# A change to a kernel

A Trainium2 kernel in Tile for eight cores. Each change is traced through the code before it is run; then its result is given, and at the end why.

## The inputs

From the reference program:

~~~python
kernel_name = 'mk_xattn_ffn_d1_seqx_r4_51124d'
~~~

The reference program's inputs, by name, type and shape, before any split over the cores:

~~~text
x: bfloat16 [2, 1024, 256]
ctx_1024: bfloat16 [2, 77, 256]
L0_xattn_Wq: bfloat16 [256, 256]
L0_xattn_Wkv: bfloat16 [32, 256]
L0_xattn_Wc: bfloat16 [256, 256]
L0_ffn_w1: bfloat16 [8, 1024, 256]
L0_ffn_w2: bfloat16 [8, 256, 512]
L0_ffn_router_w: bfloat16 [8, 256]
~~~

## The kernel

This version passes the check below.

~~~python
import math
import concourse.bass as bass
from concourse import mybir
from concourse.libnrt import PhysicalAddress, get_dma_mask_from_physical, logical_to_physical_core_id
BF = mybir.dt.bfloat16
F32 = mybir.dt.float32
ALU = mybir.AluOpType
ACTF = mybir.ActivationFunctionType
AX = mybir.AxisListType
ENG = mybir.EngineType
NK = 77
C = 96
CAP = C
HB = [(0, 6), (6, 6), (12, 4)]
def input_shard_spec():
    return {
        "x": ("core_a", ("core_b", "hbm"), None),
        "ctx_1024": ("core_a", None, None),
        "L0_ffn_w1": (("core_a", "core_b", "hbm"), None, None),
        "L0_ffn_w2": (("core_a", "core_b", "hbm"), None, None),
    }
def kernel(tc, ins, outs):
    with (
        tc.sbuf_pool(name="sb", bufs=1) as sb,
        tc.psum_pool(name="ps", bufs=3) as ps,
        tc.psum_pool(name="ps2", bufs=4) as ps2,
        tc.psum_pool(name="ps1", bufs=1) as ps1,
        tc.manual_schedule(engines={ENG.PE, ENG.Activation, ENG.DVE, ENG.Pool, ENG.SP}),
    ):
        body(tc, ins, outs, sb, ps, ps2, ps1)
def body(tc, ins, outs, sb, ps, ps2, ps1):
    nc = tc.nc
    x, ctx = ins["x"], ins["ctx_1024"]
    Wq, Wkv, Wc = ins["L0_xattn_Wq"], ins["L0_xattn_Wkv"], ins["L0_xattn_Wc"]
    w1, w2, rw = ins["L0_ffn_w1"], ins["L0_ffn_w2"], ins["L0_ffn_router_w"]
    out = outs[0]
    groups = [list(range(8))]
    PE, ACT, DVE, POOL, SP = nc.tensor, nc.scalar, nc.vector, nc.gpsimd, nc.sync
    def pa(shape, dt=F32):
        return ps.tile(shape, dt, name="pa", tag="pa")
    def pb(shape, dt=F32):
        return ps2.tile(shape, dt, name="pb", tag="pb")
    def tl(name, shape, dt=BF, **kw):
        return sb.tile(shape, dt, name=name, **kw)
    wq_sb = tl("wq_sb", [128, 2, 256])
    SP.dma_start(out=wq_sb[:], in_=Wq[:, :].rearrange("(k p) d -> p k d", p=128))
    ctx_sb = tl("ctx_sb", [NK, 256])
    ACT.dma_start(out=ctx_sb[:], in_=ctx[0])
    xo_sb = tl("xo_sb", [128, 2, 256])
    SP.dma_start(out=xo_sb[:], in_=x[0].rearrange("(p n) d -> p n d", p=128))
    wkv_sb = tl("wkv_sb", [32, 256])
    SP.dma_start(out=wkv_sb[:], in_=Wkv[:, :])
    w1_sb = tl("w1_sb", [128, 2, 4, 256])
    SP.dma_start(out=w1_sb[:], in_=w1[0].rearrange("(g p n) d -> p g n d", g=2, p=128))
    w2_sb = tl("w2_sb", [128, 2, 512])
    SP.dma_start(out=w2_sb[:], in_=w2[0].rearrange("(k p) i -> p k i", p=128))
    wc_sb = tl("wc_sb", [128, 2, 256])
    SP.dma_start(out=wc_sb[:], in_=Wc[:, :].rearrange("(k p) d -> p k d", p=128))
    rw_sb = tl("rw_sb", [8, 256])
    SP.dma_start(out=rw_sb[:], in_=rw[:, :])
    ones_bf = tl("ones_bf", [128, 128])
    DVE.memset(ones_bf[:], 1.0)
    nones = tl("nones", [128, 1])
    DVE.memset(nones[:], -1.0)
    warm = tl("warm", [128, 1], F32)
    DVE.memset(warm[:], 0.0)
    ACT.activation(warm[:], warm[:], ACTF.Exp)
    inve = tl("inve", [128, 2, 8], F32)
    DVE.memset(inve[:], math.exp(-1.0))
    nhalf = tl("nhalf", [128, 2], F32)
    DVE.memset(nhalf[:], -0.5)
    ident = tl("ident", [128, 128])
    rep = tl("rep", [NK, 3, NK])
    ismall = tl("ismall", [NK, NK])
    POOL.affine_select(out=ident[:], in_=ones_bf[:], compare_op=ALU.is_equal, fill=0.0, base=0,
                       pattern=[[-1, 128]], channel_multiplier=1)
    hmask = tl("hmask", [96, 6, NK])
    POOL.affine_select(out=hmask[:], in_=ones_bf[:96, 0:1].unsqueeze(2).broadcast_to([96, 6, NK]),
                       compare_op=ALU.is_ge, fill=0.0, base=0, pattern=[[-16, 6], [0, NK]], channel_multiplier=1)
    POOL.affine_select(out=hmask[:], in_=hmask[:], compare_op=ALU.is_ge, fill=0.0, base=15,
                       pattern=[[16, 6], [0, NK]], channel_multiplier=-1)
    kbd = tl("kbd", [103, 6, NK])
    POOL.affine_select(out=kbd[96:103], in_=nones[96:103].unsqueeze(2).broadcast_to([7, 6, NK]),
                       compare_op=ALU.is_equal, fill=0.0, base=-1, pattern=[[-1, 6], [0, NK]], channel_multiplier=1)
    kbdf = kbd[:].rearrange("p a b -> p (a b)")
    pid = DVE.partition_id()
    mst = tl("mst", [128, 2, 3, 104])
    DVE.memset(mst[:], 0.0)
    DVE.memset(mst[:, :, :, 96:97], 1.0)
    qa = tl("qa", [103, 3, 256])
    repf = rep[:].rearrange("p a b -> p (a b)")
    fill_ps = ps1.tile([128, 512], F32, name="fill", tag="px")
    def fill(n, cols=512, bank=None):
        t = bank([128, 512]) if bank else fill_ps
        for _ in range(n):
            PE.matmul(t[:, :cols], ones_bf[:], ones_bf[:].unsqueeze(1).broadcast_to([128, 4, 128])[:, :cols // 128],
                      start=True, stop=True)
    allr = tl("allr", [128, 8, 2, 256])
    wloc = tl("wloc", [NK, 1], F32)
    wall8 = tl("wall8", [NK, 8], F32)
    wp = [tl(f"wp{q}", [128, 6, 128]) for q in range(4)]
    wall = [tl(f"wall{q}", [128, 8, 768]) for q in range(4)]
    with tc.collective(replica_groups=groups, shared_outs=[w[:] for w in wall] + [allr[:], wall8[:]], sems=9) as cc:
        wqj = tl("wqj", [128, 2, 256])
        wqm = tl("wqm", [128, 2], F32)
        ACT.activation(wqj[:, 1], wq_sb[:, 1], ACTF.Copy, scale=-1.0 / 256, accum_out=wqm[:, 1:2])
        fill(5)
        t = pa([128, 2, 128], BF)
        for k in range(2):
            PE.transpose(t[:, k, 0:NK], ctx_sb[:, 128 * k:128 * k + 128], ident[:NK, :NK])
        ctxT = tl("ctxT", [128, 2, NK])
        ACT.copy(ctxT[:], t[:, :, 0:NK])
        DVE.tensor_scalar(out=wqj[:, 0], in0=wq_sb[:, 0], scalar1=-1.0 / 256, scalar2=None, op0=ALU.mult,
                          op1=ALU.add, accum_out=wqm[:, 0:1])
        wqc = tl("wqc", [128, 2, 256])
        for k in range(2):
            DVE.tensor_scalar(out=wqc[:, k], in0=wq_sb[:, k], scalar1=wqm[:, k:k + 1], scalar2=None, op0=ALU.add)
        w2v = w2_sb[:].rearrange("p k (i q) -> p k q i", q=4)
        def weights_t(q, bank=None, parts=(0, 1, 2)):
            t = bank if parts[0] == 2 else (bank or pa)([128, 6, 128], BF)
            for g in parts:
                for k in range(2):
                    src = w1_sb[:, g, q, 128 * k:128 * k + 128] if g < 2 else w2v[:, k, q, :]
                    PE.transpose(t[:, 2 * g + k, :], src, ident[:])
            return t
        def weights_b(q):
            cc.remote_dma_broadcast_einops(wall[q][:], wp[q][:].rearrange("p a b -> p (a b)"),
                                           remote_sem=cc.sems[q], repeat="R p f -> S p R f")
        xoT = tl("xoT", [128, 2, 256])
        def own_t(i):
            t = pa([128, 2, 128], BF)
            for k in range(2):
                PE.transpose(t[:, k], xo_sb[:, i, 128 * k:128 * k + 128], ident[:])
            ACT.copy(xoT[:, :, 128 * i:128 * i + 128], t[:])
        st1 = tl("st1", [128, 2, 6], F32)
        mv1 = tl("mv1", [128, 2, 2], F32)
        ve1 = tl("ve1", [128, 2], F32)
        rs1 = tl("rs1", [128, 2], F32)
        xn = tl("xn", [128, 2, 256])
        xnT = tl("xnT", [128, 2, 256])
        def variance(i):
            DVE.tensor_scalar(out=ve1[:, i:i + 1], in0=mv1[:, i, 1:2], scalar1=1e-5, scalar2=None, op0=ALU.add)
            POOL.tensor_tensor(out=rs1[:, i:i + 1], in0=ve1[:, i:i + 1], in1=nhalf[:, 0:1], op=ALU.pow)
        POOL.tensor_scalar(out=ismall[:], in0=ident[:NK, :NK], scalar1=1.0 / 1024, scalar2=None, op0=ALU.mult)
        hm2 = tl("hm2", [116, 2, 2, 17])
        for z, s, b0, cm in ((0, 0, 76, -1), (0, 1, -77, 1), (1, 0, 38, -1), (1, 1, -39, 1)):
            POOL.affine_select(out=hm2[:, z, s], in_=ones_bf[:116, 0:17], compare_op=ALU.is_ge, fill=0.0, base=b0,
                               pattern=[[0, 17]], channel_multiplier=cm)
        wqT = tl("wqT", [128, 2, 288])
        POOL.memset(wqT[:, :, 256:288], 0.0)
        fill(1, 256)
        own_t(0)
        m = pb([128, 2, NK])
        for db in range(2):
            for k in range(2):
                PE.matmul(m[:, db, :], wqc[:, k, 128 * db:128 * db + 128], ctxT[:, k, :], start=k == 0, stop=k == 1)
        own_t(1)
        t2 = pa([128, 2, 256], BF)
        def wq_t(db):
            for k in range(2):
                PE.transpose(t2[:, db, 128 * k:128 * k + 128], wq_sb[:, k, 128 * db:128 * db + 128], ident[:])
        kq = tl("kq", [128, 2, NK])
        DVE.bn_stats(out=st1[:, 0], in_=xo_sb[:, 0])
        DVE.bn_aggr(out=mv1[:, 0], in_=st1[:, 0])
        variance(0)
        DVE.tensor_copy(kq[:], m[:])
        DVE.bn_stats(out=st1[:, 1], in_=xo_sb[:, 1])
        wq_t(0)
        fill(1, 128)
        sc = [pb([128, NK]), pb([128, NK])]
        for i in range(2):
            for k in range(2):
                PE.matmul(sc[i][:], xoT[:, k, 128 * i:128 * i + 128], kq[:, k, :], start=k == 0, stop=k == 1)
        t = pa([128, 2, 32], BF)
        for k in range(2):
            PE.transpose(t[:, k, :], wkv_sb[:, 128 * k:128 * k + 128], ident[:32, :32])
        wq_t(1)
        wkvT = tl("wkvT", [128, 2, 32])
        wkrep = tl("wkrep", [128, 2, 6, 16])
        ACT.copy(wkrep[:], t[:, :, 0:16].unsqueeze(2).broadcast_to([128, 2, 6, 16]))
        ACT.copy(wqT[:, :, 0:256], t2[:])
        smx = tl("smx", [128, 2], F32)
        eq = tl("eq", [128, 2, NK])
        ties = tl("ties", [128, 2], F32)
        rtb = tl("rtb", [128, 2])
        for i in range(2):
            DVE.tensor_reduce(out=smx[:, i:i + 1], in_=sc[i][:], axis=AX.X, op=ALU.max)
            if i == 0:
                DVE.bn_aggr(out=mv1[:, 1], in_=st1[:, 1])
        for i in range(2):
            DVE.tensor_scalar(out=eq[:, i], in0=sc[i][:], scalar1=smx[:, i:i + 1], scalar2=None, op0=ALU.is_equal,
                              op1=ALU.add, accum_out=ties[:, i:i + 1])
        variance(1)
        with nc.allow_low_precision(reason="reciprocals of small counts"):
            DVE.reciprocal(rtb[:], ties[:])
        fill(1, 256)
        mk = pb([96, NK])
        for k in range(2):
            PE.matmul(mk[:], wkrep[:, k].rearrange("p a b -> p (a b)"), ctxT[:, k, :], start=k == 0, stop=k == 1)
        ksb = tl("ksb", [96, NK])
        ACT.copy(ksb[:], mk[:])
        ACT.copy(wkvT[:], t[:])
        def normed(i):
            DVE.tensor_scalar(out=xn[:, i], in0=xo_sb[:, i], scalar1=mv1[:, i, 0:1], scalar2=rs1[:, i:i + 1],
                              op0=ALU.subtract, op1=ALU.mult)
        normed(0)
        def normed_t(i):
            t = pa([128, 2, 128], BF)
            for k in range(2):
                PE.transpose(t[:, k, :], xn[:, i, 128 * k:128 * k + 128], ident[:])
            ACT.copy(xnT[:, :, 128 * i:128 * i + 128], t[:])
        def queries(i):
            tt = slice(128 * i, 128 * i + 128)
            m = pa([96, 3, 128])
            for b in range(3):
                for k in range(2):
                    PE.matmul(m[:, b], wqT[:, k, 96 * b:96 * b + 96], xnT[:, k, tt], start=k == 0, stop=k == 1)
            return m
        def q_store(i, m):
            tt = slice(128 * i, 128 * i + 128)
            ACT.copy(qa[0:96, 0, tt], m[:, 0])
            ACT.copy(qa[0:96, 1:3, tt], m[:, 1:3])
        w0t = weights_t(0, lambda shape, dt: ps1.tile(shape, dt, name="w0t", tag="px"), (0, 1))
        ACT.copy(wp[0][:, 0:4], w0t[:, 0:4])
        mw = pb([NK, 1])
        for i in range(2):
            PE.matmul(mw[:], eq[:, i], rtb[:, i:i + 1], start=i == 0, stop=i == 1)
        DVE.tensor_copy(wloc[:], mw[:])
        normed(1)
        cc.remote_dma_broadcast_einops(wall8[:], wloc[:], remote_sem=cc.sems[6], repeat="R p f -> S p (R f)")
        POOL.tensor_tensor(out=kbd[0:96], in0=ksb[:].unsqueeze(1).broadcast_to([96, 6, NK]), in1=hmask[:], op=ALU.mult)
        cc.wait_inc(cc.sems[6], 16, acquire=[wall8[:]])
        normed_t(0)
        weights_t(0, w0t, (2,))
        ACT.copy(wp[0][:, 4:6], w0t[:, 4:6])
        weights_b(0)
        normed_t(1)
        rwm = tl("rwm", [8, 1], F32)
        rwj = tl("rwj", [8, 256])
        rwc = tl("rwc", [8, 256], F32)
        rwhl = tl("rwhl", [8, 2, 256])
        DVE.tensor_scalar(out=rwj[:], in0=rw_sb[:], scalar1=-1.0 / 256, scalar2=None, op0=ALU.mult, op1=ALU.add,
                          accum_out=rwm[:])
        wk = tl("wk", [NK, 1], F32)
        dmask = tl("dmask", [NK, NK])
        v17 = tl("v17", [NK, 17])
        vbd = tl("vbd", [116, 2, 2, 17])
        off = (pid // 4) * 4
        DVE.tensor_reduce(out=wk[:], in_=wall8[:, bass.ds(off, 4)], axis=AX.X, op=ALU.add)
        DVE.tensor_scalar(out=dmask[:], in0=ismall[:], scalar1=wk[:], scalar2=-1e30, op0=ALU.is_gt, op1=ALU.mult)
        mv = pb([NK, 16])
        for k in range(2):
            PE.matmul(mv[:], ctxT[:, k, :], wkvT[:, k, 16:32], start=k == 0, stop=k == 1)
        DVE.tensor_scalar(out=v17[:, 0:16], in0=mv[:], scalar1=wk[:], scalar2=None, op0=ALU.mult)
        DVE.tensor_copy(v17[:, 16:17], wk[:])
        q0 = queries(0)
        q_store(0, q0)
        fill_ps = ps1.tile([128, 512], F32, name="fill", tag="px")
        POOL.memset(qa[96:97, :, 128:256], 1.0)
        POOL.tensor_scalar(out=rwc[:], in0=rw_sb[:], scalar1=rwm[:], scalar2=None, op0=ALU.add)
        POOL.tensor_copy(rwhl[:, 0], rwc[:])
        POOL.tensor_tensor(out=rwhl[:, 1], in0=rwc[:], in1=rwhl[:, 0], op=ALU.subtract)
        utri = tl("utri", [128, 128])
        POOL.affine_select(out=utri[:], in_=ones_bf[:], compare_op=ALU.is_gt, fill=0.0, base=0,
                           pattern=[[1, 128]], channel_multiplier=-1)
        iota = tl("iota", [128, 8, C])
        POOL.iota(iota[:], pattern=[[0, 8], [1, C]], base=1, channel_multiplier=0,
                  allow_small_or_imprecise_dtypes=True)
        w1t = weights_t(1)
        pT = tl("pT", [116, 2, 11, 128])
        rm = {}
        def rowmax_mm(i, b):
            nh = HB[b][1]
            if i:
                rm[i, b] = pb([128, 6, NK])
            mm = rm[i, b][:, 0:nh].rearrange("p a b -> p (a b)")
            if i:
                PE.matmul(mm, qa[0:97, b, 128:256], kbdf[0:97, 0:NK * nh], start=True, stop=True)
            else:
                PE.matmul(mm, qa[0:96, b, 0:128], kbdf[0:96, 0:NK * nh], start=False, stop=True)
        def rowmax_mask(b):
            nh = HB[b][1]
            rm[0, b] = pb([128, 6, NK])
            PE.matmul(rm[0, b][:, 0:nh], ones_bf[:NK, :], dmask[:].unsqueeze(1).broadcast_to([NK, nh, NK]),
                      start=True, stop=False)
        def rowmax(i, b):
            nh = HB[b][1]
            DVE.tensor_reduce(out=mst[:, i, b, 97:97 + nh], in_=rm[i, b][:, 0:nh], axis=AX.X, op=ALU.max)
        def rowmax_t(i, b0, n, copy):
            t = pa([103, 3, 128], BF)
            for b in range(b0, b0 + n):
                PE.transpose(t[:, b, :], mst[:, i, b, 0:103], ident[:])
            copy(qa[96:103, b0:b0 + n, 128 * i:128 * i + 128], t[96:103, b0:b0 + n])
        def chunk(s, i, b, col):
            PE.matmul(s, kbdf[:, col:col + 116], qa[:, b, 128 * i:128 * i + 128], start=True, stop=True)
        def probs(i, z):
            s = (pb if (z + i) % 2 else pa)([116, 4, 128])
            if z < 2:
                for tr in range(4):
                    chunk(s[:, tr], i, tr // 2, 231 * (tr % 2) + 115 * z)
                ACT.activation(pT[:, i, 4 * z:4 * z + 4], s[:], ACTF.Exp, scale=0.25)
            else:
                for c, col in enumerate((0, 115, 192)):
                    chunk(s[:, c], i, 2, col)
                ACT.activation(pT[:, i, 8:11], s[:, 0:3], ACTF.Exp, scale=0.25)
        rowmax_mask(0)
        rowmax_mm(0, 0)
        rowmax_mask(1)
        t = pb([128, NK])
        PE.matmul(t[:], ones_bf[:NK, :], dmask[:], start=True, stop=True)
        ACT.copy(wp[1][:], w1t[:])
        weights_b(1)
        ACT.copy(kbd[96:97], t[96:97].unsqueeze(1).broadcast_to([1, 6, NK]))
        rowmax_mm(0, 1)
        rowmax(0, 0)
        q1 = queries(1)
        q_store(1, q1)
        ACT.copy(rep[:], ident[:NK, :NK].unsqueeze(1).broadcast_to([NK, 3, NK]))
        rowmax_mask(2)
        rowmax_mm(0, 2)
        rowmax(0, 1)
        rowmax(0, 2)
        rowmax_mm(1, 0)
        rowmax(1, 0)
        rowmax_t(0, 0, 2, ACT.copy)
        rowmax_mm(1, 1)
        rowmax(1, 1)
        rowmax_t(0, 2, 1, ACT.copy)
        rowmax_mm(1, 2)
        rowmax(1, 2)
        probs(0, 0)
        probs(0, 1)
        rowmax_t(1, 0, 2, DVE.tensor_copy)
        probs(0, 2)
        rowmax_t(1, 2, 1, DVE.tensor_copy)
        vr = pb([128, 2, 17])
        PE.matmul(vr[:115, 0], repf[:, 0:115], v17[:], start=True, stop=True)
        PE.matmul(vr[:116, 1], repf[:, 115:231], v17[:], start=True, stop=True)
        for z, n in ((0, 115), (1, 116)):
            DVE.tensor_tensor(out=vbd[:n, z], in0=vr[:n, z].unsqueeze(1).broadcast_to([n, 2, 17]),
                              in1=hm2[:n, z], op=ALU.mult)
        probs(1, 0)
        probs(1, 1)
        probs(1, 2)
        px = [None, None]
        x2 = tl("x2", [128, 2, 256], F32)
        o_sb = tl("o_sb", [128, 2, 16, 16])
        oT = tl("oT", [128, 2, 256])
        xb = tl("xb", [128, 2, 256])
        srt = tl("srt", [128, 2, 8], F32)
        msk = tl("msk", [128, 2, 8])
        gs = tl("gs", [128, 2, 8], F32)
        ge = tl("ge", [128, 2, 8], F32)
        gsum = tl("gsum", [128, 2], F32)
        rgs = tl("rgs", [128, 2], F32)
        cw = tl("cw", [128, 2, 8, 8])
        ohw = tl("ohw", [128, 2, 6, 128])
        cnt = tl("cnt", [1, 1], mybir.dt.int32)
        pos = tl("pos", [128, 2, 8, 8])
        oh = tl("oh", [128, 2, 8, C])
        st2 = tl("st2", [128, 2, 6], F32)
        mv2 = tl("mv2", [128, 2, 2], F32)
        ve2 = tl("ve2", [128, 2], F32)
        rs2 = tl("rs2", [128, 2], F32)
        nb2 = tl("nb2", [128, 2], F32)
        def attn_pv(i):
            m = pb([128, 16, 17])
            first = True
            for z, n in ((0, 115), (1, 116)):
                for tr in range(5):
                    c = (4 * z + tr) if tr < 4 else 8 + z
                    if z == 0:
                        PE.matmul(m[:, 3 * tr:3 * tr + 2], pT[:n, i, c], vbd[:n, z], start=first, stop=False)
                        first = False
                    else:
                        for s in range(2):
                            PE.matmul(m[:, 3 * tr + 1 + s], pT[:n, i, c], vbd[:n, z, s], start=False, stop=False)
            PE.matmul(m[:, 15], pT[:116, i, 10], vbd[:116, 1, 1], start=False, stop=True)
            return m
        def attn_norm(i, m):
            rd = tl("rd", [128, 16, 1], F32, bufs=2)
            DVE.reciprocal(rd[:], m[:, :, 16:17])
            DVE.tensor_tensor(out=o_sb[:, i], in0=m[:, :, 0:16], in1=rd[:].broadcast_to([128, 16, 16]), op=ALU.mult)
        def attn_t(i, copy):
            t = pb([128, 2, 128], BF)
            for k in range(2):
                PE.transpose(t[:, k, :], o_sb[:, i, 8 * k:8 * k + 8].rearrange("p a b -> p (a b)"), ident[:])
            copy(oT[:, :, 128 * i:128 * i + 128], t[:])
        def router_mm(i):
            tt = slice(128 * i, 128 * i + 128)
            g = pb([128, 8])
            for k in range(2):
                for z in range(2):
                    PE.matmul(g[:], xoT[:, k, tt], rwT[:, k, z], start=k == 0 and z == 0, stop=False)
            for k in range(2):
                for z in range(2):
                    PE.matmul(g[:], oT[:, k, tt], gw[:, k, z], start=False, stop=k == 1 and z == 1)
            return g
        def residual(i):
            px[i] = ps1.tile([128, 256], F32, name="px", tag="px") if i == 0 else pb([128, 256])
            PE.matmul(px[i][:], ident[:], xo_sb[:, i], start=True, stop=False)
        def projected(i):
            for k in range(2):
                PE.matmul(px[i][:], oT[:, k, 128 * i:128 * i + 128], wcT[:, k, :], start=False, stop=k == 1)
        def maxes(i, g):
            DVE.max(out=srt[:, i], in_=g[:])
        def selected(i, g):
            DVE.tensor_scalar(out=msk[:, i], in0=g[:], scalar1=srt[:, i, 1:2], scalar2=None, op0=ALU.is_ge)
        def gap(i, g):
            ACT.activation(gs[:, i], g[:], ACTF.Identity, scale=-1.0, bias=srt[:, i, 0:1])
        def pos_mm(i, count=False):
            p = pb([128, 16])
            if i:
                PE.matmul(p[:, 0:8], ones_bf[:], msk[:, 0], start=True, stop=False)
            PE.matmul(p[:, 0:8], utri[:], msk[:, i], start=i == 0, stop=True)
            if count:
                for i in range(2):
                    PE.matmul(p[0:1, 8:16], ones_bf[:, 0:1], msk[:, i], start=i == 0, stop=i == 1)
            return p
        def count(p):
            DVE.tensor_reduce(out=cnt[:], in_=p[0:1, 8:16], axis=AX.X, op=ALU.max)
        def stats2(i):
            DVE.bn_stats(out=st2[:, i], in_=px[i][:])
        def aggr2(i):
            DVE.bn_aggr(out=mv2[:, i], in_=st2[:, i])
        def rstd2(i):
            DVE.tensor_scalar(out=ve2[:, i:i + 1], in0=mv2[:, i, 1:2], scalar1=1e-5, scalar2=None, op0=ALU.add)
            POOL.tensor_tensor(out=rs2[:, i:i + 1], in0=ve2[:, i:i + 1], in1=nhalf[:, 0:1], op=ALU.pow)
            POOL.tensor_scalar(out=nb2[:, i:i + 1], in0=mv2[:, i, 0:1], scalar1=rs2[:, i:i + 1], scalar2=-1.0,
                               op0=ALU.mult, op1=ALU.mult)
        def apply2(i):
            ACT.activation(xb[:, i], px[i][:], ACTF.Identity, scale=rs2[:, i:i + 1], bias=nb2[:, i:i + 1])
        def positions(i, p):
            DVE.scalar_tensor_tensor(out=pos[:, i], in0=p[:, 0:8].unsqueeze(2).broadcast_to([128, 8, 8]), scalar=1.0,
                                     in1=msk[:, i].unsqueeze(2).broadcast_to([128, 8, 8]), op0=ALU.add, op1=ALU.mult)
        def onehot(i, oh, pos, half):
            e = slice(4 * half, 4 * half + 4)
            DVE.tensor_tensor(out=oh[:, i, e].rearrange("p e (a b) -> p e a b", b=8),
                              in0=iota[:, e].rearrange("p e (a b) -> p e a b", b=8),
                              in1=pos[:, i, e].unsqueeze(2).broadcast_to([128, 4, C // 8, 8]), op=ALU.is_equal)
        def gates():
            POOL.tensor_tensor(out=gs[:], in0=gs[:], in1=rs2[:].unsqueeze(2).broadcast_to([128, 2, 8]), op=ALU.mult)
            POOL.tensor_tensor(out=ge[:], in0=inve[:], in1=gs[:], op=ALU.pow)
        def gates_n():
            DVE.tensor_reduce(out=gsum[:], in_=ge[:], axis=AX.X, op=ALU.add)
            DVE.reciprocal(rgs[:], gsum[:])
            DVE.tensor_tensor(out=cw[:], in0=ge[:].unsqueeze(3).broadcast_to([128, 2, 8, 8]),
                              in1=rgs[:].unsqueeze(2).unsqueeze(3).broadcast_to([128, 2, 8, 8]), op=ALU.mult)
        def weighted(i, z):
            def mul(out, hot, e, n):
                shape = [128, n, out.shape[2] // 8, 8]
                wt = cw[:, i, e] if isinstance(e, slice) else cw[:, i, e:e + 1].broadcast_to([128, n, 8])
                DVE.tensor_tensor(out=out.rearrange("p e (a b) -> p e a b", b=8),
                                  in0=hot.rearrange("p e (a b) -> p e a b", b=8),
                                  in1=wt.unsqueeze(2).broadcast_to(shape), op=ALU.mult)
            mul(ohw[:, i, 3 * z:3 * z + 3, 0:C], oh[:, i, 2 + 3 * z:5 + 3 * z], slice(2 + 3 * z, 5 + 3 * z), 3)
            mul(ohw[:, i, 3 * z:3 * z + 3, C:128], oh[:, i, z].rearrange("p (b s) -> p b s", b=3), z, 3)
        m0 = attn_pv(0)
        attn_norm(0, m0)
        t = pa([128, 2, 2, 8], BF)
        for z in range(2):
            for k in range(2):
                PE.transpose(t[:, k, z, :], rwhl[:, z, 128 * k:128 * k + 128], ident[:8, :8])
        rwT = tl("rwT", [128, 2, 2, 8])
        DVE.tensor_copy(rwT[:], t[:])
        w2t = weights_t(2)
        t = pa([128, 2, 256], BF)
        for db in range(2):
            for k in range(2):
                PE.transpose(t[:, db, 128 * k:128 * k + 128], wc_sb[:, k, 128 * db:128 * db + 128], ident[:])
        wcT = tl("wcT", [128, 2, 256])
        DVE.tensor_copy(wcT[:], t[:])
        ACT.copy(wp[2][:], w2t[:])
        weights_b(2)
        m1 = attn_pv(1)
        attn_t(0, ACT.copy)
        ACT.activation(warm[:], warm[:], ACTF.Silu)
        gwm = pb([128, 2, 8])
        for c in range(2):
            for k in range(2):
                for z in range(2):
                    PE.matmul(gwm[:, c], wc_sb[:, k, 128 * c:128 * c + 128], rwT[:, k, z],
                              start=k == 0 and z == 0, stop=k == 1 and z == 1)
        gw = tl("gw", [128, 2, 2, 8])
        attn_norm(1, m1)
        DVE.tensor_copy(gw[:, :, 0], gwm[:])
        DVE.tensor_tensor(out=gw[:, :, 1], in0=gwm[:], in1=gw[:, :, 0], op=ALU.subtract)
        residual(0)
        projected(0)
        stats2(0)
        attn_t(1, DVE.tensor_copy)
        g0 = router_mm(0)
        aggr2(0)
        maxes(0, g0)
        rstd2(0)
        selected(0, g0)
        residual(1)
        w3t = weights_t(3)
        projected(1)
        g1 = router_mm(1)
        p0 = pos_mm(0)
        fill(2, bank=pa)
        gap(0, g0)
        ACT.copy(wp[3][:], w3t[:])
        positions(0, p0)
        stats2(1)
        aggr2(1)
        maxes(1, g1)
        rstd2(1)
        weights_b(3)
        selected(1, g1)
        onehot(0, oh, pos, 0)
        onehot(0, oh, pos, 1)
        apply2(0)
        ACT.copy(x2[:, 0], px[0][:])
        gap(1, g1)
        p1 = pos_mm(1, count=True)
        positions(1, p1)
        onehot(1, oh, pos, 0)
        onehot(1, oh, pos, 1)
        count(p1)
        apply2(1)
        ACT.copy(x2[:, 1], px[1][:])
        gates()
        for q in range(4):
            cc.wait_inc(cc.sems[q], 16, acquire=[wall[q][:]])
        units = [(q, j) for q in range(2) for j in range(4)]
        units += [(q, j) for j in range(4) for q in (2, 3)]
        def ps1_bank(shape, dt):
            return ps1.tile(shape, dt, name="ct", tag="px")
        class Round:
            def __init__(self, name, oh, ohw):
                self.oh, self.ohw, self.name = oh, ohw, name
                self.xs = tl("xs" + name, [128, 4, 2, 2 * C])
                self.cwT = tl("cwT" + name, [128, 6, 256])
                self.ysb = tl("ysb" + name, [128, 6, 256])
                self.f = [None, None]
                self.yt = [None] * 4
                self.ybuf = {}
            def dispatch(self, s, j, i):
                for db in range(2):
                    PE.matmul(s[:, db].rearrange("p (e c) -> p e c", e=2), xb[:, i, 128 * db:128 * db + 128],
                              self.oh[:, i, 2 * j:2 * j + 2], start=i == 0 and db == 0, stop=i == 1 and db == 1)
            def gate_up(self, u):
                q, j = units[u]
                s = (ps1_bank if u == 3 and not self.name else pa)([128, 2, 2, C], F32)
                for k in range(2):
                    for gu in range(2):
                        for e in range(2):
                            c0 = 256 * gu + 128 * k
                            PE.matmul(s[:, gu, e], wall[q][:, 2 * j + e, c0:c0 + 128],
                                      self.xs[:, j, k, C * e:C * e + C], start=k + gu + e == 0, stop=k + gu + e == 3)
                gl = tl("gl" + self.name, [128, 2, C], bufs=3)
                ACT.activation(gl[:], s[:, 0], ACTF.Silu)
                yy = tl("yy" + self.name, [128, 2, C], bufs=3)
                if self.name:
                    up = tl("up" + self.name, [128, 2, C], F32)
                    ACT.copy(up[:], s[:, 1])
                    POOL.tensor_tensor(out=yy[:], in0=up[:], in1=gl[:], op=ALU.mult)
                else:
                    DVE.tensor_tensor(out=yy[:], in0=s[:, 1], in1=gl[:], op=ALU.mult)
                self.ybuf[u] = yy
            def down(self, u):
                q, j = units[u]
                for e in range(2):
                    PE.matmul(self.yt[j][:, e], self.ybuf[u][:, e], wall[q][:, 2 * j + e, 512:768],
                              start=q == 0 and e == 0, stop=q == 3 and e == 1)
            def combine_matrix(self, i, z, bank, copy):
                t = bank([128, 3, 128], BF)
                for k in range(3):
                    PE.transpose(t[:, k], self.ohw[:, i, 3 * z + k], ident[:])
                copy(self.cwT[:, 3 * z:3 * z + 3, 128 * i:128 * i + 128], t[:])
            def ys_copy(self, j, copy):
                copy(self.ysb[0:C, 2 * j - 2:2 * j], self.yt[j][:])
            def ys_third(self, k, copy):
                b = k % 3
                copy(self.ysb[C:128, k], self.yt[0][32 * b:32 * b + 32, k // 3])
            def combine(self, i, j):
                for k in (2 * j - 2, 2 * j - 1):
                    PE.matmul(self.f[i][:], self.cwT[:, k, 128 * i:128 * i + 128], self.ysb[:, k],
                              start=k == 0, stop=k == 5)
        def extra_round(r):
            posr = tl(f"pos{r}", [128, 2, 8], F32)
            ohr = tl(f"oh{r}", [128, 2, 8, C])
            ohwr = tl(f"ohw{r}", [128, 2, 6, 128])
            cwr = tl(f"cw{r}", [128, 2, 8], F32)
            R = Round(f"x{r}", ohr, ohwr)
            POOL.tensor_copy(cwr[:], cw[:, :, :, 0])
            POOL.tensor_scalar(out=posr[:], in0=pos[:, :, :, 0], scalar1=float(-CAP * r), scalar2=None, op0=ALU.add)
            for i in range(2):
                for e in range(8):
                    POOL.tensor_scalar(out=ohr[:, i, e], in0=iota[:, e], scalar1=posr[:, i, e:e + 1], scalar2=None,
                                       op0=ALU.is_equal)
                    slots = iota[:, e]
                    if e >= 2:
                        o = ohwr[:, i, e - 2, 0:C]
                    else:
                        o, slots = ohwr[:, i, 3 * e:3 * e + 3, C:128], slots.rearrange("p (b s) -> p b s", b=3)
                    POOL.tensor_scalar(out=o, in0=slots, scalar1=posr[:, i, e:e + 1],
                                       scalar2=cwr[:, i, e:e + 1], op0=ALU.is_equal, op1=ALU.mult)
            for j in range(4):
                s = pa([128, 2, 2 * C])
                for i in range(2):
                    R.dispatch(s, j, i)
                ACT.copy(R.xs[:, j], s[:])
            for i in range(2):
                for z in range(2):
                    R.combine_matrix(i, z, pa, ACT.copy)
            for j in range(4):
                R.yt[j] = pa([C, 2, 256])
                for q in range(4):
                    R.gate_up(units.index((q, j)))
                    R.down(units.index((q, j)))
                if j:
                    R.ys_copy(j, ACT.copy)
                else:
                    for k in range(6):
                        R.ys_third(k, ACT.copy)
            for i in range(2):
                R.f[i] = pa([128, 256])
                for j in range(1, 4):
                    R.combine(i, j)
                fx = tl(f"fx{r}", [128, 256], F32)
                ACT.copy(fx[:], R.f[i][:])
                POOL.tensor_tensor(out=x2[:, i], in0=fx[:], in1=x2[:, i], op=ALU.add)
        M = Round("", oh, ohw)
        s = [(pb if j >= 2 else pa)([128, 2, 2 * C]) for j in range(4)]
        for i in range(2):
            for j in range(4):
                M.dispatch(s[j], j, i)
                if i and j == 0:
                    for k in range(2):
                        DVE.tensor_copy(M.xs[:, 0, k], s[0][:, k])
                elif i:
                    (ACT.copy if j % 2 else DVE.tensor_copy)(M.xs[:, j], s[j][:])
        M.yt = [pb([C, 2, 256]) for j in range(4)]
        for u in range(16):
            if u == 12:
                ncnt = nc.values_load(cnt[0:1, 0:1], engines=[ENG.PE, ENG.Activation, ENG.Pool],
                                      skip_runtime_bounds_check_because="only compared, never an address")
            M.gate_up(u)
            if u == 4:
                gates_n()
            if 5 <= u <= 8:
                weighted((u - 5) // 2, (u - 5) % 2)
            if u in (8, 10):
                M.combine_matrix(0, u // 9, ps1_bank, DVE.tensor_copy)
            if u == 3:
                M.down(0)
            if u == 4:
                M.down(1)
            if u >= 4:
                M.down(u - 2)
            if u in (11, 12):
                M.ys_third(2 * u - 22, ACT.copy)
                M.ys_third(2 * u - 21, DVE.tensor_copy)
            if u == 13:
                M.ys_copy(1, ACT.copy)
                M.ys_third(4, DVE.tensor_copy)
        M.ys_copy(2, ACT.copy)
        M.ys_third(5, ACT.copy)
        M.f = [ps1.tile([128, 256], F32, name="f0", tag="px"), pb([128, 256])]
        M.combine(0, 1)
        M.down(14)
        M.combine_matrix(1, 0, pa, DVE.tensor_copy)
        M.down(15)
        for e in range(2):
            ACT.copy(M.ysb[0:C, 4 + e], M.yt[3][:, e])
        M.combine_matrix(1, 1, pa, DVE.tensor_copy)
        M.combine(0, 2)
        M.combine(1, 1)
        M.combine(0, 3)
        M.combine(1, 2)
        M.combine(1, 3)
        with tc.If(ncnt > CAP):
            extra_round(1)
            with tc.If(ncnt > 2 * CAP):
                extra_round(2)
        for i in range(2):
            DVE.tensor_tensor(out=allr[:, 0, i], in0=M.f[i][:], in1=x2[:, i], op=ALU.add)
        ov = out[:].flatten_outer_dims().rearrange("(r p n) d -> p r n d", r=8, p=128)
        for arm in tc.SwitchCoreId([ENG.Pool, ENG.SP], n=128):
            base = arm.logical - arm.logical % 8
            phys = [logical_to_physical_core_id(base + r) for r in range(8)]
            mask = [get_dma_mask_from_physical(p, phys[0]) for p in phys]
            r = arm.logical % 8
            for z in range(4):
                h, i = slice(64 * (z % 2), 64 * (z % 2) + 64), z // 2
                sem = cc.sems[(4, 5, 7, 8)[z]]
                if r:
                    cc.remote_dma(allr[h, r, i], allr[h, 0, i], remote_sem=sem,
                                  pid=PhysicalAddress.from_phys(phys[0]).pnc, routing_id=arm.pa.rid,
                                  dma_engine_mask=mask[r])
                else:
                    cc.wait_inc(sem, sum(bin(mask[y]).count("1") for y in range(1, 8)), acquire=[allr[h, 1:8, i]])
            if r == 0:
                for i in range(2):
                    SP.dma_start(out=ov[:, 0, i], in_=allr[:, 0, i])
                for z in range(4):
                    h, i = slice(64 * (z % 2), 64 * (z % 2) + 64), z // 2
                    SP.dma_start(out=ov[h, 1:8, i], in_=allr[h, 1:8, i])
~~~

## The check

Each version is built for the chip and then run in the instruction-level simulator with its race detector on. The run must end, and the outputs must be finite and agree with the reference within bounds. A version can fail by a data race, a semaphore race, a deadlock, NaN or inf, wrong values, a read of memory that it has not written, or a refusal by the build. The simulator fills memory that was never written with NaN and refuses most reads of bytes that still belong to an earlier tile. Tile gives a tile its slot at its first write; tiles of one tag take their slots in the order in which the code first writes them, while other ready work may be reordered; a deadlock over slots is found when the kernel is built.

## Change 1, to the kernel above

~~~diff
--- before.py
+++ after.py
@@ -500,10 +500,10 @@
         g1 = router_mm(1)
         p0 = pos_mm(0)
         fill(2, bank=pa)
+        ACT.copy(wp[3][:], w3t[:])
         gap(0, g0)
-        ACT.copy(wp[3][:], w3t[:])
+        stats2(1)
         positions(0, p0)
-        stats2(1)
         aggr2(1)
         maxes(1, g1)
         rstd2(1)
@@ -525,7 +525,7 @@
         for q in range(4):
             cc.wait_inc(cc.sems[q], 16, acquire=[wall[q][:]])
         units = [(q, j) for q in range(2) for j in range(4)]
-        units += [(q, j) for j in range(4) for q in (2, 3)]
+        units += [(2, 0), (2, 1), (3, 0), (3, 1), (2, 2), (3, 2), (2, 3), (3, 3)]
         def ps1_bank(shape, dt):
             return ps1.tile(shape, dt, name="ct", tag="px")
         class Round:
@@ -541,30 +541,34 @@
                 for db in range(2):
                     PE.matmul(s[:, db].rearrange("p (e c) -> p e c", e=2), xb[:, i, 128 * db:128 * db + 128],
                               self.oh[:, i, 2 * j:2 * j + 2], start=i == 0 and db == 0, stop=i == 1 and db == 1)
-            def gate_up(self, u):
+            def gate_up(self, u, es=(0, 1)):
                 q, j = units[u]
-                s = (ps1_bank if u == 3 and not self.name else pa)([128, 2, 2, C], F32)
+                n = len(es)
+                s = (ps1_bank if u == 3 and not self.name else pa)([128, 2, n, C], F32)
                 for k in range(2):
                     for gu in range(2):
-                        for e in range(2):
+                        for x, e in enumerate(es):
                             c0 = 256 * gu + 128 * k
-                            PE.matmul(s[:, gu, e], wall[q][:, 2 * j + e, c0:c0 + 128],
-                                      self.xs[:, j, k, C * e:C * e + C], start=k + gu + e == 0, stop=k + gu + e == 3)
-                gl = tl("gl" + self.name, [128, 2, C], bufs=3)
+                            PE.matmul(s[:, gu, x], wall[q][:, 2 * j + e, c0:c0 + 128],
+                                      self.xs[:, j, k, C * e:C * e + C], start=k + gu + x == 0, stop=k + gu + x == n + 1)
+                gl = tl(f"gl{self.name}_{n}", [128, n, C], bufs=3)
                 ACT.activation(gl[:], s[:, 0], ACTF.Silu)
-                yy = tl("yy" + self.name, [128, 2, C], bufs=3)
+                yy = tl(f"yy{self.name}_{n}", [128, n, C], bufs=3)
                 if self.name:
                     up = tl("up" + self.name, [128, 2, C], F32)
                     ACT.copy(up[:], s[:, 1])
                     POOL.tensor_tensor(out=yy[:], in0=up[:], in1=gl[:], op=ALU.mult)
                 else:
                     DVE.tensor_tensor(out=yy[:], in0=s[:, 1], in1=gl[:], op=ALU.mult)
-                self.ybuf[u] = yy
-            def down(self, u):
+                for x, e in enumerate(es):
+                    self.ybuf[u, e] = yy[:, x]
+            def down(self, u, es=(0, 1)):
                 q, j = units[u]
-                for e in range(2):
-                    PE.matmul(self.yt[j][:, e], self.ybuf[u][:, e], wall[q][:, 2 * j + e, 512:768],
-                              start=q == 0 and e == 0, stop=q == 3 and e == 1)
+                for e in es:
+                    own = isinstance(self.yt[j], list)
+                    y = self.yt[j][e][:] if own else self.yt[j][:, e]
+                    PE.matmul(y, self.ybuf[u, e], wall[q][:, 2 * j + e, 512:768],
+                              start=q == 0 and (own or e == 0), stop=q == 3 and (own or e == 1))
             def combine_matrix(self, i, z, bank, copy):
                 t = bank([128, 3, 128], BF)
                 for k in range(3):
@@ -575,8 +579,8 @@
             def ys_third(self, k, copy):
                 b = k % 3
                 copy(self.ysb[C:128, k], self.yt[0][32 * b:32 * b + 32, k // 3])
-            def combine(self, i, j):
-                for k in (2 * j - 2, 2 * j - 1):
+            def combine(self, i, j, es=(0, 1)):
+                for k in [2 * j - 2 + e for e in es]:
                     PE.matmul(self.f[i][:], self.cwT[:, k, 128 * i:128 * i + 128], self.ysb[:, k],
                               start=k == 0, stop=k == 5)
         def extra_round(r):
@@ -633,41 +637,46 @@
                         DVE.tensor_copy(M.xs[:, 0, k], s[0][:, k])
                 elif i:
                     (ACT.copy if j % 2 else DVE.tensor_copy)(M.xs[:, j], s[j][:])
-        M.yt = [pb([C, 2, 256]) for j in range(4)]
+        M.yt = [pb([C, 2, 256]) for j in range(3)] + [[pb([C, 256])]]
         for u in range(16):
             if u == 12:
                 ncnt = nc.values_load(cnt[0:1, 0:1], engines=[ENG.PE, ENG.Activation, ENG.Pool],
                                       skip_runtime_bounds_check_because="only compared, never an address")
-            M.gate_up(u)
+            if u < 15:
+                M.gate_up(u)
+            else:
+                M.gate_up(u, (0,))
+                M.gate_up(u, (1,))
             if u == 4:
                 gates_n()
             if 5 <= u <= 8:
                 weighted((u - 5) // 2, (u - 5) % 2)
             if u in (8, 10):
-                M.combine_matrix(0, u // 9, ps1_bank, DVE.tensor_copy)
+                M.combine_matrix(0, u // 9, pa, DVE.tensor_copy)
             if u == 3:
+                M.yt[3].append(ps1.tile([C, 256], F32, name="yt3", tag="px"))
                 M.down(0)
             if u == 4:
                 M.down(1)
             if u >= 4:
                 M.down(u - 2)
-            if u in (11, 12):
-                M.ys_third(2 * u - 22, ACT.copy)
-                M.ys_third(2 * u - 21, DVE.tensor_copy)
-            if u == 13:
+            if u in (12, 13):
+                M.ys_third(2 * u - 24, ACT.copy)
+                M.ys_third(2 * u - 23, DVE.tensor_copy)
+            if u == 14:
+                M.ys_third(4, DVE.tensor_copy)
+                M.ys_third(5, ACT.copy)
                 M.ys_copy(1, ACT.copy)
-                M.ys_third(4, DVE.tensor_copy)
         M.ys_copy(2, ACT.copy)
-        M.ys_third(5, ACT.copy)
-        M.f = [ps1.tile([128, 256], F32, name="f0", tag="px"), pb([128, 256])]
-        M.combine(0, 1)
+        M.f = [pb([128, 256]), pb([128, 256])]
         M.down(14)
         M.combine_matrix(1, 0, pa, DVE.tensor_copy)
-        M.down(15)
+        M.combine(0, 1)
         for e in range(2):
-            ACT.copy(M.ysb[0:C, 4 + e], M.yt[3][:, e])
+            M.down(15, (e,))
+            ACT.copy(M.ysb[0:C, 4 + e], M.yt[3][e][:])
+        M.combine(0, 2)
         M.combine_matrix(1, 1, pa, DVE.tensor_copy)
-        M.combine(0, 2)
         M.combine(1, 1)
         M.combine(0, 3)
         M.combine(1, 2)
~~~

### Trace

1. Hunks in order.
- Tail of attention: `ACT.copy(wp[3][:], w3t[:])` now precedes `gap(0, g0)`; `stats2(1)` precedes `positions(0, p0)`. Touches pa (w3t) and pb (g0, p0, px[1]).
- `units`: entries 8 to 15 become (2,0) (2,1) (3,0) (3,1) (2,2) (3,2) (2,3) (3,3).
- `gate_up`/`down`: take `es`; tags `gl_n`, `yy_n`; `ybuf` is keyed by (u, e); `yt[j]` may be a list.
- `combine` takes `es`.
- Main loop: `yt[3]` becomes one pb tile and one px tile; unit 15 is split by e; `combine_matrix(0, ..)` moves from px to pa; the `ys_*` copies move.
- Tail: `f[0]` moves from px to pb; downs, combines and copies are reordered.

2. Attention tail. w3t is filled by `weights_t(3)`, before both ACT instructions, and `weights_b(3)` still follows the copy. `stats2(1)` reads px[1], whose last matmul is in `projected(1)`, printed earlier; `aggr2(1)` still follows it. Could p1 now wait on something printed later? The pb sequence is g0, px[1], g1, p0, p1. With four slots p1 needs one of the other four released; g0's readers `maxes(0)`, `selected(0)` and `gap(0)` all stand before `pos_mm(1, count=True)`. The move is harmless.

3. Unit order against accumulation. For j=0 the units are u=0 (q0), 4 (q1), 8 (q2), 10 (q3). For j=1: 1, 5, 9, 11. For j=2: 2, 6, 12, 13. For j=3: 3, 7, 14, 15. Each j runs q in order 0 to 3, so `start=q == 0` comes first and `stop=q == 3` last. The extra rounds go through `units.index((q, j))` and every pair is still present, so they keep order too.

4. `gate_up` flags. For n=2, k+gu+x runs from 0 to 3 and stop is at n+1 = 3, as before. For n=1, x=0: the sums are 0, 1, 1, 2 and stop is at 2. Only the first matmul clears. The gu=1, k=0 matmul has no start; does it add onto stale data? The Trainium skill on PSUM says a first_mm clears the bits of the whole bank over the written quadrants, so gu=1 finds clear bits and overwrites. All 128 output partitions are covered by each. Shapes: s is [128,2,1,96], `s[:, gu, x]` is [128,96], `s[:, 0]` is [128,1,96], matching gl and yy of [128,1,96]. For e=1, x=0: weights take `2*j+e` = 7 and xs takes columns 96 to 192, which is right.

5. `ybuf`. The writer stores `yy[:, x]` under (u, e). u=0..14 store e=0 and 1; u=15 stores (15,0) and (15,1) through two calls, one element each. `down(14)` and `down(15, (e,))` find their keys. In extra rounds n=2, so `up` of [128,2,C] matches s[:, 1] and yy.

6. yy slots, three for tag yy_2. At u=3, yy3 needs yy0's slot while `M.down(0)` is printed after `M.gate_up(3)`. Does that close a circle? The waiter is the DVE multiply; PE's `down(0)` needs only yy0, and the PE matmuls of unit 3 write a ps1 tile whose older user px[0] is done. PE therefore reaches `down(0)` and DVE continues. At u=4 the same holds with `down(1)`: its matmuls take a pa slot last used by u=0, whose reads are finished. From u=5 on, yy(u-3) was read by `down(u-3)` in the previous trip. The yy_1 pair has its own three slots. No circle.

7. px slot (one). Users now: px[0], then `ct` at u=3, then `yt3`. The append occurs at u=3 before `down(0)`, but its first write is `down(3)` at u=5, e=1. By then unit 3's Silu and multiply are printed, and `down(3)` needs their result anyway. The old px users at u=8, u=10 and f0 are gone, so nothing else asks for the bank while yt3 is live until `ACT.copy(M.ysb[0:C, 4 + e], M.yt[3][e][:])`. Reference `M.yt[3][1]` exists before any use.

8. pb slots (four): yt0, yt1, yt2, yt3[0], then f0, f1. f0 is first written by `combine(0, 1)` after the loop; yt0's last readers are `ys_third(4)` and `ys_third(5)` at u=14. f1 is first written by `combine(1, 1)`; yt1's last reader is `ys_copy(1)` at u=14. Both releases precede. Even a different slot choice would find yt2 released by `ys_copy(2)`, printed before `M.f`. Two simultaneous accumulations f0 and f1 sit in different banks, so one start does not clear the other.

9. pa slots (three). `combine_matrix(0, 0, pa)` at u=8 takes a slot three tiles back: order u6, u7, u8, cm, so u6's bank, already read by Silu and multiply. At u=10 likewise (u8, cm, u9, u10, cm). At the end: 14, 15e0, 15e1, cm(1,0) reuses 14's bank; cm(1,1) reuses 15e0's. Its readers are printed earlier. All three-back readers precede.

10. Are the copies too early? yt0 completes in `down(10)` at u=12, which stands above `if u in (12, 13)`. Trip 12: thirds 0 (ACT), 1 (DVE). Trip 13: 2, 3. Trip 14: 4 (DVE), 5 (ACT). All six exist. yt1 completes in `down(11)` at u=13; `ys_copy(1)` is at 14. yt2 completes in `down(13)` at u=15; `ys_copy(2)` follows the loop.

11. Bank conflict on yt0 between ACT and DVE. Pairs 0/1, 2/3, 4/5 read partitions 0/32, 64/0, 32/64: different quadrants. Pairs across trips such as ACT k=0 and DVE k=3 share quadrant 0; Tile serializes same-bank pairs of two engines within a tensor, so they are ordered.

12. Combine operands. `combine(0, 1)` reads ysb k=0,1, rows 0 to 95 from `ys_copy(1)`, rows 96 to 127 from thirds 0 and 1; cwT columns 0 to 128 from the matrix at u=8, whose ohw came from `weighted` at u=5. `combine(0, 2)` uses `ys_copy(2)`. `combine(0, 3)` uses rows copied after each `down(15, (e,))`. `combine(1, 1)` follows cm(1,0), and `combine(1, 2)`, needing k=3, follows cm(1,1). f0 runs k=0..5 in order, f1 likewise.

13. `own` path: yt3[0] and yt3[1] each get start at q=0 (u=3) and stop at q=3 (u=15), in separate banks of 1 KiB each. Space: gl_1 and yy_1 add 2·3·192 = 1152 bytes per partition before padding, a small growth. PSUM stays 3+4+1 = 8 banks.

14. Weighing: nothing fails. The riskiest new access is yt3[1] in the single px bank, closed by unit 3's multiply, which `down(3)` must wait for, and by the removal of every later px user. Second is f0 in pb, closed by `M.ys_third(5, ACT.copy)` at u=14. The version is expected to pass.

Verdict before the run: it passes the check (chance of passing: 88 in 100).

### Result

The version passed the check.

## Why change 1 passed

A near version deadlocked:

~~~text
concourse.bass_interp.DeadlockException: Deadlock detected!
Tile pa_976 (needed by I-934, BassTileConditionalBlock from kernel.py::684) is waiting for a slot of tag 'pa' (without tag= or offset=, a tile's tag is its name) of pool 'ps' (bufs=3); only 1 of that tag's slots is held (by pa_904), but this control-flow block can't start until as many are free as its body uses.
If the tiles on a line above must be live at the same time, raise bufs= for their tag or give some of them another tag.
Core 0, ins I-1716, InstTensorTensor from kernel.py::689 deadlocked waiting for instruction I-1705, InstTensorTensor from kernel.py::629 to complete in instruction I-1716
[cut]
~~~

From that version to this one:

~~~diff
--- before.py
+++ after.py
@@ -665,12 +665,12 @@
                 M.ys_third(2 * u - 23, DVE.tensor_copy)
             if u == 14:
+                M.ys_third(4, DVE.tensor_copy)
+                M.ys_third(5, ACT.copy)
                 M.ys_copy(1, ACT.copy)
-                M.ys_third(4, DVE.tensor_copy)
         M.ys_copy(2, ACT.copy)
-        M.ys_third(5, DVE.tensor_copy)
-        M.f = [pa([128, 256]), pb([128, 256])]
-        M.combine(0, 1)
+        M.f = [pb([128, 256]), pb([128, 256])]
         M.down(14)
         M.combine_matrix(1, 0, pa, DVE.tensor_copy)
+        M.combine(0, 1)
         for e in range(2):
             M.down(15, (e,))
~~~

The place most likely to break is the life of `M.f` across `with tc.If(ncnt > CAP)`. Both tiles are still read after it by `DVE.tensor_tensor(out=allr[:, 0, i], in0=M.f[i][:], in1=x2[:, i], op=ALU.add)`. `M.f = [pb([128, 256]), pb([128, 256])]` keeps them out of `pa`. The body of `extra_round` takes PSUM only from `pa`: dispatch, `combine_matrix`, `R.yt`, `R.f`, and `gate_up`, whose `ps1_bank` choice needs `not self.name`.

The near version had `M.f = [pa([128, 256]), pb([128, 256])]`. By the message, the block cannot start until as many `pa` slots are free as its body uses, and one was held by pa_904, which must be f0, the only `pa` tile still read after the block. Counted from the hunk headers, line 684 is `with tc.If(ncnt > CAP)`, I-1716 at line 689 is the final add, and I-1705 at line 629, for which it waits, is the `x2` update inside `extra_round`. So the block waits for the add and the add for the block. The rule comes from the message; whether `ncnt` exceeds `CAP` does not matter to it.

In the kernel before the change, f0 stood in `ps1` under tag `px`, which the extra rounds never take. The `ys_third` and `combine(0, 1)` differences are not named in the message; each alone is not run.

On a chip. No chip run of this version is shown, and a pass in the simulator leaves that open.

The trace in hindsight. The forecast was right. Step 8 put f0 and f1 in pb and closed their first writes correctly, but it asked only which older tiles must be released. It never followed f0 to its last read after `tc.If`, nor counted the slots that `extra_round` needs, so the risk shown by the near version stayed unexamined.

Step 13 is false in "separate banks of 1 KiB each": each tile [C, 256] in fp32 is 1 KiB per partition, and a bank is 2 KiB.

The pass settles, for the simulator, the doubts over yt3 in the px bank (step 7), the `yy` slots (step 6) and the three-back `pa` reuse (step 9). No step rested on a left-out line.

To carry over. When a PSUM tile that is read after a Tile conditional block changes pool or tag, count the slots of that tag that the block's body uses, because by the message the block starts only once that many are free.
